# A change to a kernel

A Trainium2 kernel in Tile for eight cores. Each change is traced through the code before it is run; then its result is given, and at the end why.

## The inputs

From the reference program:

~~~python
kernel_name = 'mk_conv_preact_d2_conv_nchw512_6dc32e'
_drawn_inputs = setup_float32
def setup_float32(seed: int = 0):
    np.random.seed(seed)
    _w = jnp.asarray
    def _rec_inputs():
        import jax
        import jax.numpy as jnp
        _gk = jax.random.key(0)
        x = -9.26e-05 + 0.9999 * jax.random.normal(jax.random.fold_in(_gk, 1), (32, 512, 48, 48), jnp.float32)
        return x
    x = _rec_inputs()
    def _L0_conv_setup():
        import jax, jax.numpy as jnp
        import numpy as np
        K = 3
        M = 4
        key = jax.random.key(0)
        ks = jax.random.split(key, 10)
        N, C, H, W = (32, 512, 48, 48)
        Cm = C // M
        P = 512
        sc = 0.05
        x = jax.random.normal(ks[0], (N, C, H, W), jnp.float32)
        Wc = jax.random.normal(ks[1], (Cm, C), jnp.float32) * sc
        bc = jax.random.normal(ks[2], (Cm,), jnp.float32) * sc
        Wkk = jax.random.normal(ks[3], (K * K,), jnp.float32) * sc
        bkk = jax.random.normal(ks[4], (K * K,), jnp.float32) * sc
        Wck = jax.random.normal(ks[5], (Cm, 2), jnp.float32) * sc
        bck = jax.random.normal(ks[6], (Cm,), jnp.float32) * sc
        b_ad = jax.random.normal(ks[7], (Cm,), jnp.float32) * sc
        Wf = jax.random.normal(ks[8], (P, Cm), jnp.float32) * sc
        bf = jax.random.normal(ks[9], (P,), jnp.float32) * sc
        return {'x': x, 'Wc': Wc, 'bc': bc, 'Wkk': Wkk, 'bkk': bkk, 'Wck': Wck, 'bck': bck, 'b_ad': b_ad, 'Wf': Wf, 'bf': bf}
    _L0_conv_all = _L0_conv_setup()
    _L0_conv_in = {k: v for k, v in _L0_conv_all.items() if k in ('Wc', 'bc', 'Wkk', 'bkk', 'Wck', 'bck', 'b_ad', 'Wf', 'bf', )}
    del _L0_conv_all
    def _L1_conv_setup():
        import jax, jax.numpy as jnp
        import numpy as np
        key = jax.random.key(0)
        k1, k2 = jax.random.split(key)
        B, Cin, Cout, K, H, W = (32, 16, 16, 3, 256, 256)
        x = jax.random.normal(k1, (1, B * Cin, H, W), dtype=jnp.float32)
        kernels = jax.random.normal(k2, (B * Cout, Cin, K, K), dtype=jnp.float32)
        return {'x': x, 'kernels': kernels, 'batch_size': B}
    _L1_conv_all = _L1_conv_setup()
    _L1_conv_in = {k: v for k, v in _L1_conv_all.items() if k in ('kernels', )}
    del _L1_conv_all
    return {
        "x": x,
        "L0_conv_Wc": _L0_conv_in["Wc"],
        "L0_conv_bc": _L0_conv_in["bc"],
        "L0_conv_Wkk": _L0_conv_in["Wkk"],
        "L0_conv_bkk": _L0_conv_in["bkk"],
        "L0_conv_Wck": _L0_conv_in["Wck"],
        "L0_conv_bck": _L0_conv_in["bck"],
        "L0_conv_b_ad": _L0_conv_in["b_ad"],
        "L0_conv_Wf": _L0_conv_in["Wf"],
        "L0_conv_bf": _L0_conv_in["bf"],
        "L1_conv_kernels": _L1_conv_in["kernels"],
    }
def setup_float32(seed=0):
    import zlib
    import numpy as np
    out = dict(_drawn_inputs(seed))
    spreads = {}
    factors = {'L0_conv_bc': 8.0,
     'L0_conv_Wkk': 64.0,
     'L0_conv_bkk': 27.782,
     'L0_conv_b_ad': 44.279,
     'L0_conv_bf': 24.515}
    for name, (base, spread) in spreads.items():
        noise = np.random.default_rng([zlib.crc32(name.encode()), seed]).standard_normal(out[name].shape)
        drawn = base * np.exp(spread * noise) if base else spread * noise
        out[name] = jnp.asarray(drawn.astype(out[name].dtype))
    for name, factor in factors.items():
        out[name] = (out[name] * factor).astype(out[name].dtype)
    return out
def setup_inputs():
    return {k: jnp.asarray(v).astype(jnp.bfloat16) for k, v in setup_float32(0).items()}
~~~

## The kernel

This version passes the check below.

~~~python
import concourse.bass as bass
import concourse.tile as tile
from concourse import mybir
from concourse.libnrt import (
    PhysicalAddress,
    get_dma_mask_from_physical,
    logical_to_physical_core_id,
)
BF = mybir.dt.bfloat16
F32 = mybir.dt.float32
ALU = mybir.AluOpType
ACT = mybir.ActivationFunctionType
AX = mybir.AxisListType
ENG = mybir.EngineType
NS = 4
NB = 4
HW = 2304
CH = [(0, 10), (10, 10), (20, 10), (30, 10), (40, 8)]
TAPS = [(-1, -1), (-1, 0), (-1, 1), (0, -1), (0, 1), (1, -1), (1, 0), (1, 1), (0, 0)]
def input_shard_spec():
    return {"x": (("core_a", "core_b", "hbm"), None, None, None)}
def _select(nc, t, pattern, conds, base_val):
    nc.gpsimd.memset(t, base_val)
    for base, mult, steps in conds:
        nc.gpsimd.affine_select(t, t, [[s, n] for s, n in zip(steps, pattern)], ALU.is_ge, 0.0, base=base,
                                channel_multiplier=mult)
def kernel(tc, ins, outs):
    nc = tc.nc
    out = outs[0]
    x = ins["x"]
    from contextlib import ExitStack
    with ExitStack() as es:
        wp = es.enter_context(tc.sbuf_pool(name="wts", bufs=1))
        xp = es.enter_context(tc.sbuf_pool(name="xp", bufs=1))
        sp = es.enter_context(tc.sbuf_pool(name="work", bufs=1))
        st = es.enter_context(tc.sbuf_pool(name="stat", bufs=2))
        rp = es.enter_context(tc.sbuf_pool(name="recv", bufs=1))
        su = es.enter_context(tc.sbuf_pool(name="setup", bufs=1))
        psA = psL = es.enter_context(tc.psum_pool(name="psA", bufs=6))
        psS = es.enter_context(tc.psum_pool(name="psS", bufs=2))
        slots = [[rp.tile([128, HW], BF, name=f"slot{c}_{i}") for i in range(2)] for c in range(1, 8)]
        _compute(tc, nc, ins, x, wp, xp, sp, st, su, psA, psL, psS, out, slots)
def _compute(tc, nc, ins, x, wp, xp, sp, st, su, psA, psL, psS, out, slots, exchange=True):
        X = [[xp.tile([128, HW], BF, name=f"X{s}_{b}") for b in range(NB)] for s in range(NS)]
        def load(s):
            for b in range(NB):
                nc.sync.dma_start(X[s][b][:], x[s, b * 128:(b + 1) * 128].rearrange("c h w -> c (h w)"))
        lr = su.tile([1, 2, 9], BF, name="lr")
        wr = su.tile([1, 384], BF, name="wr")
        nc.scalar.dma_start(wr[:, 0:256], ins["L0_conv_Wck"].rearrange("o j -> (o j)").unsqueeze(0))
        nc.scalar.dma_start(lr[:, 0, :], ins["L0_conv_Wkk"][:].unsqueeze(0))
        nc.scalar.dma_start(lr[:, 1, :], ins["L0_conv_bkk"][:].unsqueeze(0))
        nc.scalar.dma_start(wr[:, 256:384], ins["L0_conv_bck"][:].unsqueeze(0))
        load(0)
        wc_sb = su.tile([128, 512], BF, name="wc_sb")
        nc.sync.dma_start(wc_sb[:], ins["L0_conv_Wc"][:, :])
        k_sb = su.tile([128, 4, 144], BF, name="k_sb")
        nc.sync.dma_start(k_sb[:], ins["L1_conv_kernels"].rearrange("(b p) i k l -> p b (i k l)", p=128))
        wf_sb = su.tile([128, 4, 128], BF, name="wf_sb")
        nc.sync.dma_start(wf_sb[:], ins["L0_conv_Wf"].rearrange("(b p) c -> p b c", p=128))
        vr = wp.tile([6, 128], BF, name="vr")
        nc.sync.dma_start(vr[0:1, :], ins["L0_conv_bc"][:].unsqueeze(0))
        nc.sync.dma_start(vr[1:2, :], ins["L0_conv_b_ad"][:].unsqueeze(0))
        nc.sync.dma_start(vr[2:6, :], ins["L0_conv_bf"].rearrange("(b p) -> b p", p=128))
        for s in range(1, NS):
            load(s)
        ones_f = wp.tile([128, 1], F32, name="ones_f")
        nc.vector.memset(ones_f[:], 1.0)
        warm = wp.tile([128, 1], F32, name="warm")
        nc.scalar.activation(warm[:], ones_f[:], ACT.Abs_reciprocal_sqrt)
        eps = wp.tile([128, 1], F32, name="eps")
        nc.vector.memset(eps[:], 1e-5)
        ones_r = wp.tile([1, 16], BF, name="ones_r")
        nc.vector.memset(ones_r[:], 1.0)
        identb = wp.tile([128, 128], BF, name="identb")
        G16 = wp.tile([128, 8, 16], F32, name="G16")
        Gn = wp.tile([128, 128], F32, name="Gn")
        bd = wp.tile([128, 4, 16], BF, name="bd")
        bd2 = su.tile([128, 4, 16], BF, name="bd2")
        s64 = wp.tile([128, 64], BF, name="s64")
        hm = wp.tile([128, 2], F32, name="hm")
        L = su.tile([1, 3, 9, 12], BF, name="L")
        W3 = su.tile([1, 3, 128], BF, name="W3")
        with tc.manual_schedule(engines={ENG.Pool}):
            _select(nc, identb[:], [128], [(0, 1, [-1]), (0, -1, [1])], 1.0)
            _select(nc, G16[:], [8, 16], [(0, 1, [-16, 0]), (15, -1, [16, 0])], 1.0 / 16.0)
            nc.gpsimd.memset(L[:], 0.0)
            nc.gpsimd.memset(L[:, 1].rearrange("p t k -> p (t k)")[:, 1:108:13], 1.0)
            nc.gpsimd.memset(L[:, 2, :, 11:12], 1.0)
            nc.gpsimd.tensor_copy(L[:, 0, :, 0:1], lr[:, 0, :].unsqueeze(2))
            nc.gpsimd.tensor_copy(L[:, 0, :, 10:11], lr[:, 1, :].unsqueeze(2))
            nc.gpsimd.tensor_copy(W3[:, 0:2, :], wr[:, 0:256].rearrange("p (o j) -> p j o", j=2))
            nc.gpsimd.tensor_copy(W3[:, 2, :], wr[:, 256:384])
            nc.gpsimd.tensor_scalar(bd2[:], G16[:, 4:8, :], 16.0, None, op0=ALU.mult)
            nc.gpsimd.tensor_scalar(bd[:], G16[:, 0:4, :], 16.0, None, op0=ALU.mult)
            nc.gpsimd.tensor_tensor(bd[:], bd[:], bd2[:], ALU.add)
            fpad = [wp.tile([128, 50, 50], BF, name=f"fpad{i}") for i in range(2)]
            nc.gpsimd.memset(fpad[0][:, 0:50:49, :], 0.0)
            nc.gpsimd.memset(fpad[0][:, 1:49, 0:50:49], 0.0)
            nc.gpsimd.tensor_tensor(s64[:], identb[:, 0:64], identb[:, 64:128], ALU.add)
            nc.gpsimd.tensor_scalar(Gn[:], G16[:].rearrange("p a b -> p (a b)"), 1.0 / 2304.0, None, op0=ALU.mult)
            _select(nc, hm[:], [2], [(0, 1, [-64]), (63, -1, [64])], 1.0)
            KE = su.tile([128, 4, 9, 4, 16], BF, name="KE")
            for b in range(NB):
                kv = k_sb[:, b, :].rearrange("p (i t) -> p t i", t=9)
                nc.gpsimd.tensor_copy(KE[:, b], kv.unsqueeze(2).broadcast_to([128, 9, 4, 16]))
            nc.gpsimd.memset(fpad[1][:, 0:50:49, :], 0.0)
            nc.gpsimd.memset(fpad[1][:, 1:49, 0:50:49], 0.0)
        gsT = [wp.tile([12, 128], BF, name=f"gsT{i}") for i in range(2)]
        for g in gsT:
            nc.vector.memset(g[:], 1.0)
        vf = wp.tile([128, 6], F32, name="vf")
        bc, bad, bf = vf[:, 0:1], vf[:, 1:2], vf[:, 2:6]
        WcT = wp.tile([128, 4, 128], BF, name="WcT")
        WfT = wp.tile([128, 4, 128], BF, name="WfT")
        R = wp.tile([12, 9, 128], BF, name="R")
        L1W = wp.tile([128, 4, 9, 64], BF, name="L1W")
        KS = wp.tile([128, 4, 64], F32, name="KS")
        KS2 = wp.tile([128, 4, 2, 64], BF, name="KS2")
        def setup_w(which):
            if which == 0:
                pv = psS.tile([128, 6], BF, name="pv", tag="S")
                nc.tensor.transpose(pv[:], vr[:], identb[0:6, 0:6])
                nc.vector.tensor_copy(vf[:], pv[:])
            src, dst = ((wc_sb[:].rearrange("p (b c) -> p b c", b=4), WcT), (wf_sb[:], WfT))[which]
            pt = psA.tile([128, 4, 128], BF, name="pt", tag="A")
            for b in range(NB):
                nc.tensor.transpose(pt[:, b, :], src[:, b, :], identb[:])
            nc.scalar.copy(dst[:], pt[:])
        prs = []
        def setup_r_mm():
            for t in range(3):
                pr = psL.tile([12, 3, 128], F32, name="pr", tag="A")
                for u in range(3):
                    for j in range(3):
                        nc.tensor.matmul(pr[:, u, :], L[:, j, 3 * t + u, :], W3[:, j, :], start=j == 0, stop=j == 2)
                prs.append(pr)
        def setup_r_ev():
            for t in range(3):
                nc.scalar.copy(R[:, 3 * t:3 * t + 3, :], prs[t][:])
        def keep_warm(n):
            pw = psA.tile([128, 512], F32, name="pw", tag="A")
            for _ in range(n):
                nc.tensor.matmul(pw[:, 0:128], identb[:], identb[:], start=True, stop=True)
        bdv = bd[:].rearrange("p g i -> p (g i)")
        order = [(dy + 1) * 3 + dx + 1 for (dy, dx) in TAPS]
        pas = {}
        def setup_l1_mm(b):
            pa = psL.tile([128, 8, 64], F32, name="pa", tag="A")
            pc = psS.tile([128, 64], F32, name="pc", tag="S")
            kv = KE[:, b].rearrange("p t g i -> p t (g i)")
            for t in range(9):
                for a in range(2):
                    dst = pc[64 * a:64 * a + 64, :] if t == 8 else pa[64 * a:64 * a + 64, t, :]
                    nc.tensor.matmul(dst, kv[:, order[t], :], identb[:, 64 * a:64 * a + 64], start=True, stop=True,
                                     tile_position=(0, 64 * a))
            pas[b] = (pa, pc)
        def setup_l1_ev(b):
            pa, pc = pas[b]
            nc.vector.tensor_tensor(L1W[:, b, 8, :], pc[:], bdv, ALU.mult)
            nc.vector.tensor_tensor(L1W[:, b, 0:8, :], pa[:], bdv.unsqueeze(1).broadcast_to([128, 8, 64]), ALU.mult)
            ks = KS[:, b, :]
            nc.gpsimd.tensor_tensor(ks, L1W[:, b, 0, :], L1W[:, b, 1, :], ALU.add)
            for t in range(2, 9):
                nc.gpsimd.tensor_tensor(ks, ks, L1W[:, b, t, :], ALU.add)
            for a in range(2):
                nc.gpsimd.tensor_scalar(KS2[:, b, a, :], ks, hm[:, a:a + 1], None, op0=ALU.mult)
        G16f = G16[:].rearrange("p a b -> p (a b)")
        class S:
            pass
        def stats0():
            c = S()
            c.sv = st.tile([128, 4, 12], F32, name="sv")
            nc.vector.memset(c.sv[:, :, 2:3], 0.0)
            pms = []
            pm4 = psS.tile([128, 4, 128], F32, name="pm0", tag="S")
            prev = []
            for b in range(NB):
                xt = X[0][b]
                jk = sp.tile([128, HW], BF, name="jk0", tag="xpad", bufs=4)
                nc.scalar.activation(jk[:], xt[:], ACT.Square, scale=1.0 / 48.0, accum_out=c.sv[:, b, 1:2])
                pm = pm4[:, b, :]
                for q in range(18):
                    nc.tensor.matmul(pm, identb[:], xt[:, q * 128:(q + 1) * 128], start=q == 0, stop=q == 17)
                pms.append(pm)
                ops = [op for _, op in maxops(c, xt, b)]
                ops[0]()
                if prev:
                    prev.pop(0)()
                ops[1]()
                if prev:
                    prev.pop(0)()
                    mean(c, pms[b - 1], b - 1)
                    prev.pop(0)()
                prev = ops[2:]
            prev.pop(0)()
            mean(c, pms[3], 3)
            prev.pop(0)()
            prev.pop(0)()
            return c
        def mean_mm(c, s, b):
            if b == 0:
                c.pm = psS.tile([128, 4, 128], F32, name="pm4", tag="S")
            for q in range(18):
                nc.tensor.matmul(c.pm[:, b, :], identb[:], X[s][b][:, q * 128:(q + 1) * 128], start=q == 0,
                                 stop=q == 17)
        def mean(c, pm, b):
            jk2 = sp.tile([128, 128], BF, name="jk2", tag="jk2")
            nc.vector.tensor_scalar(jk2[:], pm, 1.0 / 2304.0, 0.0, op0=ALU.mult, op1=ALU.add,
                                    accum_out=c.sv[:, b, 0:1])
        def maxops(c, xt, b):
            src = xt[:].rearrange("p (a r w) -> p a (r w)", a=3, r=16)
            mx = sp.tile([128, 3, 384], BF, name="mx", bufs=2)
            def first():
                nc.vector.tensor_tensor(mx[:], src[:, :, 0:384], src[:, :, 384:768], ALU.max)
            def half(n):
                return lambda: nc.vector.tensor_tensor(mx[:, :, 0:n], mx[:, :, 0:n], mx[:, :, n:2 * n], ALU.max)
            def last():
                nc.vector.tensor_reduce(c.sv[:, b, 3:12], mx[:, :, 0:48].rearrange("p a (c w) -> p a c w", c=3),
                                        axis=AX.X, op=ALU.max)
            return [(0.67, first), (0.4, half(192)), (0.3, half(96)), (0.2, half(48)), (0.25, last)]
        def stats_tasks(s):
            c = S()
            c.sv = st.tile([128, 4, 12], F32, name="sv")
            dve, act = [], []
            for b in range(NB):
                xt = X[s][b]
                for k in range(2):
                    def square(xt=xt, b=b, k=k):
                        jk = sp.tile([128, 1152], BF, name="jk", tag="jk")
                        nc.scalar.activation(jk[:], xt[:, k * 1152:(k + 1) * 1152], ACT.Square, scale=1.0 / 48.0,
                                             accum_out=c.sv[:, b, 1 + k:2 + k])
                    act.append((1.1, square))
                box = []
                def start(xt=xt, b=b, box=box):
                    box.extend(op for _, op in maxops(c, xt, b))
                    box[0]()
                dve.append((0.67, start))
                for i, us in ((1, 0.4), (2, 0.3), (3, 0.2), (4, 0.25)):
                    dve.append((us, lambda i=i, box=box: box[i]()))
            return c, dve, act
        def norm(s, c, between=None):
            pg = psS.tile([128, 4, 3], F32, name="pg", tag="S")
            nc.tensor.matmul(pg[:], G16f, c.sv[:, :, 0:3], start=True, stop=True)
            if between:
                between()
            gm = st.tile([128, 4, 3], F32, name="gm")
            c.cv = st.tile([128, 4, 10], BF, name="cv")
            nc.vector.tensor_copy(gm[:], pg[:])
            nv = st.tile([128, 4], F32, name="nv")
            nc.vector.tensor_tensor(nv[:], gm[:, :, 0], gm[:, :, 0], ALU.mult)
            nc.vector.tensor_tensor(gm[:, :, 1], gm[:, :, 1], gm[:, :, 2], ALU.add)
            nc.vector.tensor_tensor(c.cv[:, :, 0], c.sv[:, :, 0], gm[:, :, 0], ALU.subtract)
            nc.vector.tensor_tensor(nv[:], nv[:], gm[:, :, 1], ALU.subtract)
            rstd = st.tile([128, 4], F32, name="rstd")
            nc.scalar.activation(rstd[:], nv[:], ACT.Abs_reciprocal_sqrt, scale=-1.0, bias=eps[:])
            nc.vector.tensor_tensor(c.cv[:, :, 1:10], c.sv[:, :, 3:12], gm[:, :, 0:1].broadcast_to([128, 4, 9]),
                                    ALU.subtract)
            c.nmb = st.tile([128, 2, 4], BF, name="nmb")
            nc.vector.tensor_scalar(c.nmb[:, 0, :], gm[:, :, 0], -1.0, None, op0=ALU.mult)
            c.Wcs = st.tile([128, 4, 128], BF, name="Wcs")
            for b in range(NB):
                nc.vector.tensor_scalar(c.Wcs[:, b, :], WcT[:, b, :], rstd[:, b:b + 1], None, op0=ALU.mult)
            nc.vector.scalar_tensor_tensor(c.nmb[:, 1, :], gm[:, :, 0], -1.0, c.nmb[:, 0, :], ALU.mult, ALU.subtract)
        def fbias(s, c):
            pf = psS.tile([128, 1], F32, name="pf", tag="S")
            for b in range(NB):
                for k in range(2):
                    nc.tensor.matmul(pf[:], c.Wcs[:, b, :], c.nmb[:, k, b:b + 1], start=(b == 0 and k == 0),
                                     stop=(b == NB - 1 and k == 1))
            c.fb = st.tile([128, 1], F32, name="fb")
            nc.vector.tensor_tensor(c.fb[:], pf[:], bc, ALU.add)
        def pooled(s, c):
            gT = gsT[s % 2]
            pq = psS.tile([128, 132], F32, name="pq", tag="S")
            for b in range(NB):
                nc.tensor.matmul(pq[0:10, 0:128], c.cv[:, b, :], c.Wcs[:, b, :], start=b == 0, stop=False)
            nc.tensor.matmul(pq[0:10, 0:128], ones_r[0:1, 0:10], vr[0:1, :], start=False, stop=True)
            nc.scalar.activation(gT[0:10, :], pq[0:10, 0:128], ACT.Relu)
        def fconv_mm(s, c, ci):
            r0, nr = CH[ci]
            pA = psA.tile([128, nr, 48], F32, name="pA", tag="A")
            for b in range(NB):
                nc.tensor.matmul(pA[:], c.Wcs[:, b, :], X[s][b][:, r0 * 48:(r0 + nr) * 48], start=b == 0,
                                 stop=b == NB - 1)
            return pA
        def fconv_ev(s, c, ci, pA):
            r0, nr = CH[ci]
            nc.scalar.activation(fpad[s % 2][:, 1 + r0:1 + r0 + nr, 1:49], pA[:], ACT.Relu, bias=c.fb[:])
        def dynw(s, c, t):
            if t == 0:
                c.dW = st.tile([128, 9, 128], BF, name="dW", tag="dW", bufs=1)
            pd = psL.tile([128, 3, 128], F32, name="pd", tag="A")
            nc.tensor.matmul(pd[:], gsT[s % 2][:], R[:, 3 * t:3 * t + 3, :], start=True, stop=True)
            nc.vector.tensor_scalar(c.dW[:, 3 * t:3 * t + 3, :], pd[:], 0.0, None, op0=ALU.max)
        SQ = (((0, 20), (20, 10), (30, 10), (40, 8)), ((0, 20), (20, 28)))
        def f1(s, c, b, i):
            r0, nr = CH[i]
            pX = psL.tile([128, nr, 48], F32, name="pX", tag="A")
            nc.tensor.matmul(pX[:], WfT[:, b, :], c.y[:, r0:r0 + nr, :], start=True, stop=True)
            nc.vector.scalar_tensor_tensor(
                c.xpad[b][:, 1 + r0:1 + r0 + nr, 1:49], pX[:], bf[:, b:b + 1],
                X[s][b][:, r0 * 48:(r0 + nr) * 48].rearrange("p (r w) -> p r w", w=48),
                ALU.add, ALU.add, accum_out=c.s1[b][:, i:i + 1])
        def sq(s, c, b, j):
            r0, nr = SQ[b > 0][j]
            jk = sp.tile([128, nr, 48], BF, name="jk3", tag="jk")
            nc.scalar.activation(jk[:], c.xpad[b][:, 1 + r0:1 + r0 + nr, 1:49], ACT.Square,
                                 accum_out=c.s1[b][:, 5 + j:6 + j])
        def dyn_mm(s, c, i):
            r0, nr = CH[i]
            fp = fpad[s % 2]
            pA = psA.tile([128, nr, 48], F32, name="pY", tag="A")
            for t in range(9):
                dy, dx = t // 3, t % 3
                nc.tensor.matmul(pA[:], c.dW[:, t, :], fp[:, r0 + dy:r0 + dy + nr, dx:dx + 48], start=t == 0,
                                 stop=t == 8)
            nc.scalar.activation(c.y[:, r0:r0 + nr, :], pA[:], ACT.Identity, bias=bad)
        def norm1_a(s, c, b):
            s1 = c.s1[b]
            pg1 = psS.tile([128, 9], F32, name="pg1", tag="S")
            e = 5 + len(SQ[b > 0])
            nc.tensor.matmul(pg1[:, 0:e], Gn[:], s1[:, 0:e], start=True, stop=True)
            m1 = st.tile([128, 2], F32, name="m1")
            nc.vector.reduce_sum(m1[:, 0:1], pg1[:, 0:5], axis=AX.X)
            nc.vector.reduce_sum(m1[:, 1:2], pg1[:, 5:e], axis=AX.X)
            nv1 = st.tile([128, 1], F32, name="nv1")
            nc.vector.scalar_tensor_tensor(nv1[:], m1[:, 0:1], m1[:, 0:1], m1[:, 1:2], ALU.mult, ALU.subtract)
            r1 = st.tile([128, 1], F32, name="r1")
            nc.scalar.activation(r1[:], nv1[:], ACT.Abs_reciprocal_sqrt, scale=-1.0, bias=eps[:])
            xpad = c.xpad[b]
            nc.scalar.activation(xpad[:, 0:50:49, :], m1[:, 0:1].unsqueeze(2).broadcast_to([128, 2, 50]), ACT.Copy)
            nc.scalar.activation(xpad[:, 1:49, 0:50:49], m1[:, 0:1].unsqueeze(2).broadcast_to([128, 48, 2]), ACT.Copy)
            c.n1[b] = (m1, r1)
        def norm1_b(s, c, b):
            m1, r1 = c.n1[b]
            KW = st.tile([128, 9, 64], BF, name="KW")
            nc.vector.tensor_scalar(KW[:, 0:8, :], L1W[:, b, 0:8, :], r1[:], None, op0=ALU.mult)
            nc.vector.scalar_tensor_tensor(KW[:, 8, :], L1W[:, b, 8, :], r1[:], s64[:], ALU.mult, ALU.add)
            nc.vector.scalar_tensor_tensor(m1[:, 0:1], m1[:, 0:1], -1.0, r1[:], ALU.mult, ALU.mult)
            mr = st.tile([128, 2], BF, name="mr")
            nc.vector.tensor_copy(mr[:, 0:1], m1[:, 0:1])
            nc.vector.tensor_tensor(mr[:, 1:2], m1[:, 0:1], mr[:, 0:1], ALU.subtract)
            c.kw[b] = (KW, mr)
        def conv1(s, c, b, hooks):
            xpad = c.xpad[b]
            KW, mr = c.kw[b]
            nb1 = st.tile([128, 2], F32, name="nb1")
            for k in range(3):
                pl = [psL.tile([128, 8, 48], F32, name=f"pl{a}", tag="A") for a in range(2)]
                for t, (dy, dx) in enumerate(TAPS):
                    for a in range(2):
                        for h in range(2):
                            r0 = 24 * h + 8 * k + 1 + dy
                            nc.tensor.matmul(
                                pl[a][64 * h:64 * h + 64], KW[64 * a:64 * a + 64, t, :],
                                xpad[64 * a:64 * a + 64, r0:r0 + 8, 1 + dx:49 + dx],
                                start=t == 0, stop=t == 8, tile_position=(64 * a, 64 * h))
                if k == 0:
                    pbz = psS.tile([128, 2], F32, name="pbz", tag="S")
                    for a in range(2):
                        for h in range(2):
                            for j in range(2):
                                nc.tensor.matmul(pbz[64 * h:64 * h + 64, a:a + 1], KS2[:, b, a, :], mr[:, j:j + 1],
                                                 start=j == 0, stop=j == 1, tile_position=(0, 64 * h))
                    nc.vector.tensor_copy(nb1[:], pbz[:])
                for a in range(2):
                    o = X[s][b][:, a * 1152 + k * 384:a * 1152 + (k + 1) * 384].rearrange("p (r w) -> p r w", w=48)
                    if (a + k) % 2 == 0 and (b % 2 or k):
                        nc.vector.tensor_scalar(o, pl[a][:], nb1[:, a:a + 1], None, op0=ALU.add)
                    else:
                        nc.scalar.activation(o, pl[a][:], ACT.Identity, bias=nb1[:, a:a + 1])
                hooks[k]()
        class Background:
            def __init__(self):
                self.q = ([], [])
                self.owed = [0.0, 0.0]
            def fill(self, dve, act):
                self.q = (dve, act)
                self.owed = [0.0, 0.0]
            def __call__(self, *us):
                for i in range(2):
                    self.owed[i] += us[i]
                    while self.q[i] and self.owed[i] > 0:
                        t, op = self.q[i].pop(0)
                        self.owed[i] -= t
                        op()
        bg = Background()
        def f_chunk(s, c, i):
            p = fconv_mm(s, c, i)
            if i == 0:
                fbias(s, c)
            fconv_ev(s, c, i, p)
            if i == 1:
                pooled(s, c)
        with tc.manual_schedule(engines={ENG.PE, ENG.DVE, ENG.Activation}):
            c = stats0()
            setup_r_mm()
            setup_w(0)
            def gap():
                setup_l1_mm(0)
                keep_warm(20)
            norm(0, c, gap)
            setup_l1_ev(0)
            setup_r_ev()
            for i in range(5):
                f_chunk(0, c, i)
                if i >= 2:
                    dynw(0, c, i - 2)
            setup_w(1)
            n, dve, act = stats_tasks(1)
            bg.fill(dve, act)
            for s in range(NS):
                c.y = sp.tile([128, 48, 48], BF, name="y", tag="y")
                c.xpad = [sp.tile([128, 50, 50], BF, name="xpad", tag="xpad", bufs=4) for b in range(NB)]
                c.s1 = [st.tile([128, 9], F32, name="s1", bufs=5) for b in range(NB)]
                c.n1, c.kw = {}, {}
                for i in range(5):
                    dyn_mm(s, c, i)
                    if i >= 1:
                        for b in range(2):
                            f1(s, c, b, i - 1)
                    if i >= 2:
                        sq(s, c, 0, i - 2)
                    if i < 4:
                        bg(0.8, (1.3, 1.3, 0.6, 0)[i])
                f1(s, c, 0, 4)
                sq(s, c, 0, 3)
                f1(s, c, 1, 4)
                f1(s, c, 2, 0)
                if n:
                    mean_mm(n, s + 1, 0)
                else:
                    keep_warm(16)
                norm1_a(s, c, 0)
                f1(s, c, 2, 1)
                sq(s, c, 1, 0)
                sq(s, c, 1, 1)
                if n:
                    mean_mm(n, s + 1, 1)
                else:
                    keep_warm(16)
                if s == 0:
                    setup_l1_mm(1)
                norm1_b(s, c, 0)
                if s == 0:
                    setup_l1_ev(1)
                def h00():
                    norm1_a(s, c, 1)
                    f1(s, c, 2, 2)
                    f1(s, c, 2, 3)
                    sq(s, c, 2, 0)
                    if s == 0:
                        setup_l1_mm(2)
                    if n:
                        mean_mm(n, s + 1, 2)
                def h01():
                    norm1_b(s, c, 1)
                    f1(s, c, 2, 4)
                    if s == 0:
                        setup_l1_ev(2)
                    sq(s, c, 2, 1)
                    if n:
                        mean_mm(n, s + 1, 3)
                def h02():
                    f1(s, c, 3, 0)
                    f1(s, c, 3, 1)
                    if s == 0:
                        setup_l1_mm(3)
                    if n:
                        for b in range(NB):
                            mean(n, n.pm[:, b, :], b)
                    bg(0.6, 0.8)
                def h10():
                    norm1_a(s, c, 2)
                    f1(s, c, 3, 2)
                    sq(s, c, 3, 0)
                    if s == 0:
                        setup_l1_ev(3)
                    bg(0.6, 0.5)
                def h11():
                    norm1_b(s, c, 2)
                    f1(s, c, 3, 3)
                    f1(s, c, 3, 4)
                    sq(s, c, 3, 1)
                    bg(0, 0.4)
                def h12():
                    bg(1.0, 1.1)
                def h20():
                    norm1_a(s, c, 3)
                    bg(0.9, 1.1)
                def h21():
                    norm1_b(s, c, 3)
                    bg(0.9, 1.1)
                def h22():
                    bg(99, 99)
                def h30():
                    if n:
                        norm(s + 1, n)
                def h31():
                    if n:
                        f_chunk(s + 1, n, 0)
                def h32():
                    if n:
                        f_chunk(s + 1, n, 1)
                        f_chunk(s + 1, n, 2)
                        dynw(s + 1, n, 0)
                        f_chunk(s + 1, n, 3)
                        dynw(s + 1, n, 1)
                        f_chunk(s + 1, n, 4)
                        dynw(s + 1, n, 2)
                conv1(s, c, 0, (h00, h01, h02))
                conv1(s, c, 1, (h10, h11, h12))
                conv1(s, c, 2, (h20, h21, h22))
                if s + 2 < NS:
                    nn, dve, act = stats_tasks(s + 2)
                    bg.fill(dve, act)
                else:
                    nn = None
                conv1(s, c, 3, (h30, h31, h32))
                c, n = n, nn
        if not exchange:
            return
        def store(n, b, t):
            for h in range(2):
                dst = out[n, b * 128:(b + 1) * 128].rearrange("(a c) r w -> c a (r w)", a=2)[:, :, h * 1152:(h + 1) * 1152]
                nc.sync.dma_start(dst, t[64 * h:64 * h + 64, :].rearrange("p (a j) -> p a j", a=2))
        allslots = [t[:] for pair in slots for t in pair]
        with tc.collective(replica_groups=[list(range(8))], sems=16, shared_outs=allslots) as cc:
            arr, credit = cc.sems[0:14], cc.sems[14:16]
            for arm in tc.SwitchCoreId([ENG.Pool, ENG.SP], n=512):
                rank = arm.logical % 8
                base = arm.logical - rank
                def addr(r):
                    phys = logical_to_physical_core_id(base + r, arm.node_id_4)
                    return PhysicalAddress.from_phys(phys, node_id=arm.node_id_4)
                me = addr(rank)
                if rank == 0:
                  with tc.manual_schedule(engines={ENG.Pool, ENG.SP}):
                    for i in range(NS * NB):
                        s, b = divmod(i, NB)
                        store(s, b, X[s][b])
                        for c in range(1, 8):
                            pa = addr(c)
                            slot = slots[c - 1][i % 2]
                            inc = bin(get_dma_mask_from_physical(pa.phys, me.phys)).count("1")
                            cc.wait_inc(arr[(c - 1) * 2 + i % 2], inc, acquire=[slot[:]])
                            store(c * NS + s, b, slot)
                            if i + 2 < NS * NB:
                                cc.remote_sem_update(credit[i % 2], pid=pa.pnc, routing_id=pa.rid,
                                                     dma_engine_mask=get_dma_mask_from_physical(me.phys, pa.phys),
                                                     release=[slot[:]])
                else:
                    z = addr(0)
                    mask = get_dma_mask_from_physical(me.phys, z.phys)
                    back = bin(get_dma_mask_from_physical(z.phys, me.phys)).count("1")
                    for i in range(NS * NB):
                        s, b = divmod(i, NB)
                        if i >= 2:
                            cc.wait_inc(credit[i % 2], back, block_collective=True)
                        cc.remote_dma(slots[rank - 1][i % 2][:], X[s][b][:], remote_sem=arr[(rank - 1) * 2 + i % 2],
                                      pid=z.pnc, routing_id=z.rid, dma_engine_mask=mask)
~~~

## The check

Each version is built for the chip and then run in the instruction-level simulator with its race detector on. The run must end, and the outputs must be finite and agree with the reference within bounds. A version can fail by a data race, a semaphore race, a deadlock, NaN or inf, wrong values, a read of memory that it has not written, or a refusal by the build. The simulator fills memory that was never written with NaN and refuses most reads of bytes that still belong to an earlier tile. Tile gives a tile its slot at its first write; tiles of one tag take their slots in the order in which the code first writes them, while other ready work may be reordered; a deadlock over slots is found when the kernel is built.

## Change 1, to the kernel above

~~~diff
--- before.py
+++ after.py
@@ -115,7 +115,8 @@
         WfT = wp.tile([128, 4, 128], BF, name="WfT")
         R = wp.tile([12, 9, 128], BF, name="R")
         L1W = wp.tile([128, 4, 9, 64], BF, name="L1W")
-        KS = wp.tile([128, 4, 64], F32, name="KS")
+        ksum = su.tile([128, 4, 16], BF, name="ksum")
+        kse = su.tile([128, 4, 4, 16], BF, name="kse")
         KS2 = wp.tile([128, 4, 2, 64], BF, name="KS2")
         def setup_w(which):
             if which == 0:
@@ -159,12 +160,20 @@
             pa, pc = pas[b]
             nc.vector.tensor_tensor(L1W[:, b, 8, :], pc[:], bdv, ALU.mult)
             nc.vector.tensor_tensor(L1W[:, b, 0:8, :], pa[:], bdv.unsqueeze(1).broadcast_to([128, 8, 64]), ALU.mult)
-            ks = KS[:, b, :]
-            nc.gpsimd.tensor_tensor(ks, L1W[:, b, 0, :], L1W[:, b, 1, :], ALU.add)
-            for t in range(2, 9):
-                nc.gpsimd.tensor_tensor(ks, ks, L1W[:, b, t, :], ALU.add)
+        def setup_ks_sum():
+            with nc.allow_low_precision("the bias matmul takes bf16 tap sums"):
+                nc.vector.reduce_sum(ksum[:].rearrange("p b i -> p (b i)"),
+                                     k_sb[:].rearrange("p b (i t) -> p (b i) t", t=9), axis=AX.X)
+            nc.gpsimd.tensor_copy(kse[:], ksum[:].unsqueeze(2).broadcast_to([128, 4, 4, 16]))
+        def setup_ks():
+            pk = psS.tile([128, 4, 64], F32, name="pk", tag="S")
+            for b in range(NB):
+                for a in range(2):
+                    nc.tensor.matmul(pk[64 * a:64 * a + 64, b, :], kse[:, b].rearrange("p g i -> p (g i)"),
+                                     identb[:, 64 * a:64 * a + 64], start=True, stop=True, tile_position=(0, 64 * a))
             for a in range(2):
-                nc.gpsimd.tensor_scalar(KS2[:, b, a, :], ks, hm[:, a:a + 1], None, op0=ALU.mult)
+                nc.vector.scalar_tensor_tensor(KS2[:, :, a, :], pk[:], hm[:, a:a + 1],
+                                               bdv.unsqueeze(1).broadcast_to([128, 4, 64]), ALU.mult, ALU.mult)
         G16f = G16[:].rearrange("p a b -> p (a b)")
         class S:
             pass
@@ -393,7 +402,7 @@
             fconv_ev(s, c, i, p)
             if i == 1:
                 pooled(s, c)
-        with tc.manual_schedule(engines={ENG.PE, ENG.DVE, ENG.Activation}):
+        with tc.manual_schedule(engines={ENG.PE, ENG.DVE, ENG.Activation, ENG.Pool}):
             c = stats0()
             setup_r_mm()
             setup_w(0)
@@ -403,6 +412,7 @@
             norm(0, c, gap)
             setup_l1_ev(0)
             setup_r_ev()
+            setup_ks_sum()
             for i in range(5):
                 f_chunk(0, c, i)
                 if i >= 2:
@@ -442,6 +452,7 @@
                     keep_warm(16)
                 if s == 0:
                     setup_l1_mm(1)
+                    setup_ks()
                 norm1_b(s, c, 0)
                 if s == 0:
                     setup_l1_ev(1)
~~~

### Trace

1. The diff, hunk by hunk.
 - Allocation: `KS` (fp32, 1024 bytes per partition) goes. `ksum` (bf16, 128 bytes) and `kse` (bf16, 512 bytes) come from `su`.
 - `setup_l1_ev`: loses its Pool adds and the two Pool writes of `KS2`, keeping the two DVE multiplies from `pc` and `pa` into `L1W`.
 - New `setup_ks_sum`: a DVE reduction of `k_sb` into `ksum`, then a Pool broadcast copy into `kse`.
 - New `setup_ks`: a PSUM tile `pk` from `psS`, tag "S", eight PE matmuls, and two DVE writes of `KS2`.
 - The main `manual_schedule` also takes `ENG.Pool`.
 - `setup_ks_sum()` is called after `setup_r_ev()`.
 - `setup_ks()` is called at s = 0, between `setup_l1_mm(1)` and `norm1_b(s, c, 0)`.

2. Reduction shapes. `k_sb[:].rearrange("p b (i t) -> p (b i) t", t=9)` turns [128, 4, 144] into [128, 64, 9]. The reduction over the last axis gives [128, 64], which is `ksum[:].rearrange("p b i -> p (b i)")`. The first output sums elements 0 to 8 of block 0, the last sums elements 135 to 143 of block 3. The output is bf16, and the call stands inside `nc.allow_low_precision(...)`. `k_sb` is written by its DMA, and the tracked dependence makes the DVE wait. No gap here.

3. The broadcast copy. `ksum[:].unsqueeze(2).broadcast_to([128, 4, 4, 16])` matches `kse` [128, b, g, i]. Both tensors are in SBUF, so Pool may touch them; the rule in the Trainium skill's PSUM page that GpSimd has no PSUM access is not met. Every byte of `kse` is written before the matmuls read it.

4. Does the new path compute the same `KS2`? For block b and half a, the stationary operand is [128, 64] and the moving operand is `identb[:, 64 * a:64 * a + 64]`. The output row (g, i), column o, is therefore the tap sum of output channel 64a + o at input i. It lands on partitions 64a to 64a + 63, as `pa` does in `setup_l1_mm`. The masks follow: `bdv` selects the group and `hm[:, a:a + 1]` selects the half. The old path summed bf16 taps in fp32 and rounded to bf16; the new one rounds the fp32 sum to bf16, and a product with identity and 0/1 masks keeps it. The tap order does not matter for a sum. Values agree.

5. Operands of the new DVE instruction. `pk[:]` is [128, 4, 64] fp32, 1024 bytes, inside one bank. `hm` is an fp32 [128, 1] scalar in SBUF, `bdv` broadcast is in SBUF, and the output `KS2[:, :, a, :]` is [128, 4, 64] in SBUF. Only one tensor input is in PSUM, which the engine permits. Each of the eight matmuls is its own group with `start=True, stop=True`, so a later clear of written-bits costs no sum.

6. First reader of `KS2`: the `pbz` matmuls in `conv1(s, c, 0, ...)`, after `norm1_b`. `setup_ks` precedes that call, so all four blocks would be written by then. The removed Pool chain takes with it the waits around `KS`, which no longer exists.

7. Pool under manual order. In the main block the only Pool instruction left is the `kse` copy; the earlier Pool work is in its own manual block. The copy waits on the DVE reduction, which waits on a load. Neither needs anything later on Pool. Does this alone close a cycle? No.

8. The slots of tag "S". `psS` has `bufs=2`, and every `psS` tile uses tag "S". Live tiles at s = 0, walked in code order:
 - `mean_mm(n, s + 1, 0)` runs, since `n` came from `stats_tasks(1)`. It first writes `pm4`: one slot. Its readers are the `mean(n, n.pm[:, b, :], b)` calls in `h02`, deep inside `conv1` of block 0.
 - `norm1_a(s, c, 0)` writes `pg1`: second slot. Its two `reduce_sum` reads follow directly, so this slot comes back.
 - `mean_mm(n, s + 1, 1)` adds to the same `pm4`.
 - `setup_l1_mm(1)` writes `pc` in the slot that `pg1` left. The readers of `pc` are in `setup_l1_ev(1)`, called after `norm1_b`.
 - `setup_ks()` now first writes `pk`.
 At that write `pm4` and `pc` hold both slots.

9. Can either slot come free before `pk` is written? `pc` is released after `nc.vector.tensor_tensor(L1W[:, b, 8, :], pc[:], bdv, ALU.mult)` with b = 1. That DVE instruction stands after the two `scalar_tensor_tensor` instructions of `setup_ks`, which read `pk`. The block is `manual_schedule` over PE, DVE, Activation and Pool, so DVE keeps the code order and the read of `pc` cannot move ahead. The readers of `pm4` are on DVE too, later still. `pm4` also still has PE writes to come: `mean_mm(n, s + 1, 2)` in `h00` and b = 3 in `h01`, behind the `pk` matmuls on PE.

10. The cycle: the `pk` matmul waits for a slot; the slot waits for the DVE read of `pc` in `setup_l1_ev(1)`; that read waits behind `KS2`'s instruction on DVE; that instruction waits for the `pk` matmul. Could the version before have had the same three tiles live? Between `setup_l1_mm(1)` and `setup_l1_ev(1)` it had only `norm1_b`, which uses no PSUM, so two slots sufficed. The next "S" tile, `pbz`, came after `pc` was released.

11. Remaining places. Tag "A" gains no tile. SBUF shrinks by 384 bytes. The collective part is untouched.

12. Weighing: the arithmetic, the operands and the added Pool copy hold. The slot count does not: three live tiles of tag "S" meet two slots with PE and DVE both pinned to code order, on every schedule. A deadlock over slots is found when the kernel is built, so the forecast is a deadlock reported there, before any value is computed.

Verdict before the run: it deadlocks (chance of passing: 3 in 100).

### Result

The version deadlocked.

~~~text
concourse.bass_interp.DeadlockException: Deadlock detected!
Tile pk_731 (needed by I-732, InstMatmult from kernel.py::172) is waiting for a slot of tag 'S' of pool 'psS' (bufs=2); all of that tag's slots are held by pc_712, pm4_656.
If the tiles on a line above must be live at the same time, raise bufs= for their tag or give some of them another tag.
Core 0, ins I-733, InstMatmult from kernel.py::172 deadlocked waiting for instruction I-732, InstMatmult from kernel.py::172 to start in instruction I-733
Core 0, ins I-734, InstMatmult from kernel.py::172 deadlocked waiting for instruction I-732, InstMatmult from kernel.py::172 to start in instruction I-734
Core 0, ins I-736, InstMatmult from kernel.py::172 deadlocked waiting for instruction I-734, InstMatmult from kernels/tile_own_b
~~~

## Trying a fix

Steps 8 to 10 found this fault. The message's `pk_731`, needed by I-732, finds both slots of tag 'S' held by `pc_712` and `pm4_656`. The repair must let DVE release `pc` before `pk` is written, still ahead of `pbz`, which reads `KS2`.

~~~diff
--- before.py
+++ after.py
@@ -453,8 +453,8 @@
                 if s == 0:
                     setup_l1_mm(1)
-                    setup_ks()
                 norm1_b(s, c, 0)
                 if s == 0:
                     setup_l1_ev(1)
+                    setup_ks()
                 def h00():
                     norm1_a(s, c, 1)
~~~

After the move `setup_l1_ev(1)` reads `pc` before anything on DVE waits for `pk`, so `pk` takes that slot beside `pm4`. The two `KS2` writes then free it for `pbz`, and `pg1` in `h00` follows the copy out of `pbz`, as before. At most two tiles of tag S are live. PE waits there for `norm1_b`'s DVE work, whose inputs come from earlier PE and Activation work. Wrong `KS2` values, hidden so far by the deadlock, are the remaining risk; the masks and shapes look right, so a pass is likely. Chance of passing: 91 in 100.

The patched version passed the check.

The run confirms that the patch cures the slot deadlock and that the values agree; the patched version was not run on a chip. It keeps the whole change: the `pk` matmuls now wait for the DVE read of `pc`, behind `norm1_b`. "The repair must let DVE release `pc` before `pk` is written" is too strong: the message also names another tag as a cure. The two pools' 6 + 2 slots already take all eight PSUM banks, so that would be the existing tag "A" of `psA`.

## Why change 1 failed

The deciding rule, from the check's text and the message, is that a tile waits at its first write until its tag has a free slot; here `manual_schedule` also kept DVE from reading `pc` ahead of the `KS2` writes, which wait for `pk`.

On a chip. The build stops while the instructions are being ordered, so no program exists and nothing reaches a chip.

The trace in hindsight. The forecast was right, and steps 8 to 10 decided it. Step 11's "SBUF shrinks by 384 bytes" recounts as 1024 - 128 - 512 = 384. Step 7's claim that the Pool copy alone closes no cycle is borne out: the patched version keeps that copy and `ENG.Pool` in the manual schedule, and it passed. Only the place of the `setup_ks()` call differs, so the same run settles the value and operand doubts of steps 2 to 5, within the check's bounds. Step 4's "The tap order does not matter for a sum" is not exact for fp32: the old chain added the taps in the order of `TAPS`, and another order may round differently, which can also change the bf16 result. Step 6's demand, that `KS2` be written before the `pbz` matmuls, still holds at the new place.

To carry over. When a tile is added to a tag, list the tiles of that tag still in use at its first write, including long-lived ones such as `pm4`. If they hold every slot, the last use of one of them must be able to run without the new tile; on an engine held to code order, a use that stands behind a reader of the new tile cannot.
